# Spreading and throttling the expert scatter and gather DMAs across the layer's schedule, and reordering the last attention store against the next block's loads

A Trainium2 kernel in raw Bass, reviewed for correctness before it was run.

## The reference

~~~python
import numpy as np
import jax
import jax.numpy as jnp
def _softmax(x, axis=-1):
    return jax.nn.softmax(x, axis=axis)
def _gelu(x):
    return jax.nn.gelu(x, approximate=True)
def _silu(x):
    return jax.nn.silu(x)
def _sigmoid(x):
    return jax.nn.sigmoid(x)
def _layernorm(x, axis=-1, eps=1e-05):
    m = jnp.mean(x, axis=axis, keepdims=True)
    v = jnp.var(x, axis=axis, keepdims=True)
    return (x - m) / jnp.sqrt(v + eps)
def _scatter_add(tgt, idx, src, axis=0):
    return tgt.at[idx].add(src)
def _segment_sum(src, seg, n):
    return jax.ops.segment_sum(src, seg, n)
kernel_name = 'mk_sandwich_d1_jaxref_r4_3895c6'
def setup_inputs(seed: int=0):
    np.random.seed(seed)
    _w = jnp.asarray
    def _L0_attn_setup():
        import jax, jax.numpy as jnp
        import numpy as np
        import math
        B, S, D = (4, 512, 256)
        H = 16
        HD = D // H
        DL = 64
        LAMBDA_DECAY = 0.01
        key = jax.random.key(seed)
        ks = jax.random.split(key, 8)
        sc = lambda fan_in: 1.0 / math.sqrt(fan_in)
        return {'x': jax.random.normal(ks[0], (B, S, D), dtype=jnp.float32), 'W_q': jax.random.normal(ks[1], (D, D), dtype=jnp.float32) * sc(D), 'W_k': jax.random.normal(ks[2], (D, D), dtype=jnp.float32) * sc(D), 'W_v': jax.random.normal(ks[3], (D, D), dtype=jnp.float32) * sc(D), 'W_o': jax.random.normal(ks[4], (D, D), dtype=jnp.float32) * sc(D), 'W_down_kv': jax.random.normal(ks[5], (D, DL), dtype=jnp.float32) * sc(D), 'W_up_k': jax.random.normal(ks[6], (DL, D), dtype=jnp.float32) * sc(DL), 'W_up_v': jax.random.normal(ks[7], (DL, D), dtype=jnp.float32) * sc(DL)}
    _L0_attn_in = _L0_attn_setup()
    def _L0_ffn_setup():
        import jax, jax.numpy as jnp
        import numpy as np
        HIDDEN = 256
        N_ROUTED = 16
        N_SHARED = 2
        TOP_K = 2
        MID_R = HIDDEN // 4
        MID_S = HIDDEN // 2
        key = jax.random.key(seed)
        ks = jax.random.split(key, 8)
        s = 0.02
        return {'x': jax.random.normal(ks[0], (2, 256, HIDDEN), dtype=jnp.float32), 'router_w': jax.random.normal(ks[1], (HIDDEN, N_ROUTED), dtype=jnp.float32) * s, 'wg_r': jax.random.normal(ks[2], (N_ROUTED, HIDDEN, MID_R), dtype=jnp.float32) * s, 'wu_r': jax.random.normal(ks[3], (N_ROUTED, HIDDEN, MID_R), dtype=jnp.float32) * s, 'wd_r': jax.random.normal(ks[4], (N_ROUTED, MID_R, HIDDEN), dtype=jnp.float32) * s, 'wg_s': jax.random.normal(ks[5], (N_SHARED, HIDDEN, MID_S), dtype=jnp.float32) * s, 'wu_s': jax.random.normal(ks[6], (N_SHARED, HIDDEN, MID_S), dtype=jnp.float32) * s, 'wd_s': jax.random.normal(ks[7], (N_SHARED, MID_S, HIDDEN), dtype=jnp.float32) * s}
    _L0_ffn_in = _L0_ffn_setup()
    _d = {'L0_attn_x': _L0_attn_in['x'], 'L0_attn_W_q': _L0_attn_in['W_q'], 'L0_attn_W_k': _L0_attn_in['W_k'], 'L0_attn_W_v': _L0_attn_in['W_v'], 'L0_attn_W_o': _L0_attn_in['W_o'], 'L0_attn_W_down_kv': _L0_attn_in['W_down_kv'], 'L0_attn_W_up_k': _L0_attn_in['W_up_k'], 'L0_attn_W_up_v': _L0_attn_in['W_up_v'], 'L0_ffn_router_w': _L0_ffn_in['router_w'], 'L0_ffn_wg_r': _L0_ffn_in['wg_r'], 'L0_ffn_wu_r': _L0_ffn_in['wu_r'], 'L0_ffn_wd_r': _L0_ffn_in['wd_r'], 'L0_ffn_wg_s': _L0_ffn_in['wg_s'], 'L0_ffn_wu_s': _L0_ffn_in['wu_s'], 'L0_ffn_wd_s': _L0_ffn_in['wd_s']}
    _x0 = _d['L0_attn_x']
    _d['L0_attn_x'] = jax.random.normal(jax.random.fold_in(jax.random.key(seed), 1), (2, 2048, 256), dtype=_x0.dtype)
    del _x0
    return _d
def reference(L0_attn_x, L0_attn_W_q, L0_attn_W_k, L0_attn_W_v, L0_attn_W_o, L0_attn_W_down_kv, L0_attn_W_up_k, L0_attn_W_up_v, L0_ffn_router_w, L0_ffn_wg_r, L0_ffn_wu_r, L0_ffn_wd_r, L0_ffn_wg_s, L0_ffn_wu_s, L0_ffn_wd_s):
    def _L0_attn_ref(x, W_q, W_k, W_v, W_o, W_down_kv, W_up_k, W_up_v):
        import jax, jax.numpy as jnp
        import numpy as np
        import math
        B, S, D = (4, 512, 256)
        H = 16
        HD = D // H
        DL = 64
        LAMBDA_DECAY = 0.01
        b, s, d = x.shape
        q = x @ W_q
        k = x @ W_k
        v = x @ W_v
        latent_kv = (k + v) @ W_down_kv
        k_rec = (latent_kv @ W_up_k).reshape(b, s, H, HD).transpose(0, 2, 1, 3)
        v_rec = (latent_kv @ W_up_v).reshape(b, s, H, HD).transpose(0, 2, 1, 3)
        qh = q.reshape(b, s, H, HD).transpose(0, 2, 1, 3)
        scores = jnp.einsum('bhqd,bhkd->bhqk', qh, k_rec) / math.sqrt(d)
        t = jnp.arange(s, dtype=jnp.float32)
        decay = jnp.exp(-LAMBDA_DECAY * jnp.abs(t[:, None] - t[None, :]))
        scores = scores * decay[None, None, :, :]
        attn = jax.nn.softmax(scores, axis=-1)
        out = jnp.einsum('bhqk,bhkd->bhqd', attn, v_rec)
        out = out.transpose(0, 2, 1, 3).reshape(b, s, d)
        return out @ W_o
    def _L0_ffn_ref(x, router_w, wg_r, wu_r, wd_r, wg_s, wu_s, wd_s):
        import jax, jax.numpy as jnp
        import numpy as np
        HIDDEN = 256
        N_ROUTED = 16
        N_SHARED = 2
        TOP_K = 2
        MID_R = HIDDEN // 4
        MID_S = HIDDEN // 2
        orig_shape = x.shape
        flat = x.reshape(-1, orig_shape[-1])
        gs = jnp.einsum('td,ndm->tnm', flat, wg_s)
        us = jnp.einsum('td,ndm->tnm', flat, wu_s)
        out = jnp.einsum('tnm,nmd->td', jax.nn.silu(gs) * us, wd_s)
        logits = (flat @ router_w).astype(jnp.float32)
        probs = jax.nn.softmax(logits, axis=-1)
        weights, indices = jax.lax.top_k(probs, TOP_K)
        weights = weights / (weights.sum(axis=-1, keepdims=True) + 1e-09)
        weights = weights.astype(x.dtype)
        comb = jnp.sum(jax.nn.one_hot(indices, N_ROUTED, dtype=x.dtype) * weights[..., None], axis=1)
        g = jnp.einsum('td,edm->tem', flat, wg_r)
        u = jnp.einsum('td,edm->tem', flat, wu_r)
        h = jax.nn.silu(g) * u
        h = h * comb[:, :, None]
        out = out + jnp.einsum('tem,emd->td', h, wd_r)
        return out.reshape(orig_shape)
    x = L0_attn_x
    x = x + _layernorm(_L0_attn_ref(_layernorm(x, axis=-1), L0_attn_W_q, L0_attn_W_k, L0_attn_W_v, L0_attn_W_o, L0_attn_W_down_kv, L0_attn_W_up_k, L0_attn_W_up_v), axis=-1)
    x = x + _layernorm(_L0_ffn_ref(_layernorm(x, axis=-1), L0_ffn_router_w, L0_ffn_wg_r, L0_ffn_wu_r, L0_ffn_wd_r, L0_ffn_wg_s, L0_ffn_wu_s, L0_ffn_wd_s), axis=-1)
    return x
_drawn_inputs = setup_inputs
def setup_inputs(seed=0):
    import zlib
    import numpy as np
    out = dict(_drawn_inputs(seed))
    spreads = {}
    factors = {}
    for name, (base, spread) in spreads.items():
        noise = np.random.default_rng([zlib.crc32(name.encode()), seed]).standard_normal(out[name].shape)
        drawn = base * np.exp(spread * noise) if base else spread * noise
        out[name] = jnp.asarray(drawn.astype(out[name].dtype))
    for name, factor in factors.items():
        out[name] = (out[name] * factor).astype(out[name].dtype)
    return out
~~~

## The kernel before

This version passed the check below.

Parts that the change does not touch are left out, as marked.

~~~python
import numpy as np
import concourse.bass as bass
from concourse import mybir
from contextlib import ExitStack
F32 = mybir.dt.float32
U32 = mybir.dt.uint32
I32 = mybir.dt.int32
BF16 = mybir.dt.bfloat16
F32R = mybir.dt.float32r
ALU = mybir.AluOpType
ACT = mybir.ActivationFunctionType
AX = mybir.AxisListType
P = 128
B, S, D = 2, 2048, 256
T = B * S
H, HD = 16, 16
LAT = 64
DECAY = 0.01
KD = D // P
STRIP = 32
KT = S // P
CH = 512
QC = S // CH
CT = CH // P
NB = T // CH
NE, MR = 16, 64
NSH, MS = 2, 128
HT = (NSH * MS + NE * MR) // P
EPT = P // MR
LN_EPS = 1e-5
TOP_EPS = 1e-9
SAFE = 60.0
STACK_ROWS = 6 * HD
STACK_DMAS = 12
TILE_ROWS = 4 * HD
HALVES_DMAS = 16
BF16_ONES = float(np.array([0x3F803F80], np.uint32).view(np.float32)[0])
PRIME = 2
NT = 48
ROWS_X = NE * S
FLAGS = 936
def aligned(at):
    return (at + 31) // 32 * 32
def emit(nc, io):
    ctx = ExitStack()
    with ctx:
        sb = lambda n, s, d=F32: ctx.enter_context(nc.sbuf_tensor(n, s, d))
        given = []
        def sem(n):
            given.append(nc.alloc_semaphore(n))
# ... lines 51 to 65 left out
        ps = ctx.enter_context(nc.psum_tensor("ps", [P, 8, CH], F32))
        dram = lambda n, s: nc.dram_tensor(n, s, F32, kind="Internal").ap()
        attn_dram = dram("attn_dram", [T, D])
        halves_dram = nc.dram_tensor("halves_dram", [4, B * H, HD, 2, S], F32, kind="Internal").ap()
        xs_dram = [dram(f"xs_dram{b}", [ROWS_X, D]) for b in range(B)]
        y_dram = [dram(f"y_dram{b}", [NT * P, D]) for b in range(B)]
        parts_dram = nc.dram_tensor("parts_dram", [4, 3, B * H, HD, S], BF16, kind="Internal").ap()
# ... lines 73 to 79 left out
        with nc.If(beyond == 1):
# ... lines 81 to 83 left out
            common["sem"] = lambda n: nc.alloc_semaphore("s_" + n)
# ... lines 85 to 95 left out
def chunk_at(c):
    return slice(c * CH, (c + 1) * CH) if isinstance(c, int) else bass.ds(c * CH, CH)
def store_parts(sp, parts_dram, part, rows, cols, which, done):
    for a in range(2):
        dst = parts_dram[2 * which + a].rearrange("i h d s -> i (h d) s")[:, rows, cols]
        sp.dma_start(dst.rearrange("i r s -> r i s"), part[:, which, a]).then_inc(done, 16)
def load_stack(sp, stack, parts_dram, m, par, done):
    for kind in range(4):
        src = parts_dram[kind].rearrange("i h d s -> i (h d) s")[:, bass.ds(m * HD, HD)]
        for pt, row, count in ((0, 0, 3), (1, 3, 2), (2, 5, 1)):
            parts = src[pt:pt + 1].to_broadcast([count, HD, S]) if kind < 2 else src[0:count]
            sp.dma_start(stack[row * HD:(row + count) * HD, par, kind, :], parts).then_inc(done, 16)
def store_halves(sp, halves_dram, part, rows, c, which, done):
    at = (c % 2) * (S // 2) + (c // 2) * CH if which == 0 else c * CH
    cols = slice(at, at + CH) if isinstance(at, int) else bass.ds(at, CH)
    for a in range(2):
        dst = halves_dram[2 * which + a].rearrange("h d i s -> (h d) i s")[rows, :, cols]
        sp.dma_start(dst, part[:, which, a]).then_inc(done, 16)
def load_halves(sp, K_st, Q_st, halves_dram, m, par, done):
    for a in range(2):
        keys = halves_dram[2 + a].rearrange("h d i s -> (h d) i s")[bass.ds(m * HD, HD)]
        queries = halves_dram[a].rearrange("h d i s -> (h d i) s")[bass.ds(m * 2 * HD, 2 * HD)]
        for g in range(2):
            for i in range(2):
                at = g * TILE_ROWS + 2 * HD * i
                src = keys[:, i:i + 1, :].to_broadcast([HD, 2, S])
                sp.dma_start(K_st[at:at + 2 * HD, par, a, :].bitcast(F32), src).then_inc(done, 16)
                src = queries[:, g * (S // 2):(g + 1) * (S // 2)]
                sp.dma_start(Q_st[at:at + 2 * HD, par, a, :].bitcast(F32), src).then_inc(done, 16)
def prologue(nc, io, sem, ident, xT, V_all, decay, small, w_qk, w_unit, K_st, Q_st, work, ps, halves_dram, **_):
    w_k = carve(work, 0, KD, D)
# ... lines 127 to 159 left out
    with nc.Block() as block:
# ... lines 161 to 204 left out
        def _(dve):
# ... lines 206 to 227 left out
            for n in range(NB):
                dve.wait_ge(x_in[n % 4], 16 * (n // 4 + 1))
                for j in range(CT):
                    i = nc.vector.bn_stats(bn[:, n, j], xin[:, n % 4, j])
                i.then_inc(stats, 1)
                dve.wait_ge(stats, n + 1)
                for j in range(CT):
                    i = nc.vector.bn_aggr(mv[:, n, j], bn[:, n, j])
                i.then_inc(aggr, 1)
                dve.wait_ge(aggr, n + 1)
                nc.vector.tensor_scalar(neg_mean[:, n], mv[:, n, :, 0], -1.0, None, ALU.mult)
                nc.vector.tensor_scalar(ve[:, n], mv[:, n, :, 1], LN_EPS, None, ALU.add).then_inc(var_eps, 1)
                if n == 1:
                    dve.wait_ge(eff_ps, 1)
# ... lines 242 to 326 left out
def attention(nc, sem, ident, xT, V_all, decay, small, w_qk, w_unit, K_st, Q_st, work, ps, attn_dram, halves_dram, first_block, **_):
# ... lines 328 to 340 left out
    FALL, RISE = 0, 1
    ACC = 6
# ... lines 343 to 348 left out
    NSTEP = KT
    HALF = S // 2
    NHALF = 2 * NSTEP
    NPAIR = B * H // 2
    PPU = P // HD // 2
    SCALE = 1.0 / D ** 0.5
    PREPS = 2 * (NPAIR - PPU)
# ... lines 356 to 388 left out
    with nc.Block() as block:
        @block.sync
        def _(sp):
            def store_att(it):
                wait(sp, "att_sb", 2 * it + 2)
                dst = attn_dram.rearrange("(b t p) (u d) -> b u p t d", b=B, p=P, d=2 * HD)
                sp.dma_start(dst[bass.ds(it // (H // 2), 1), bass.ds(it % (H // 2), 1)].rearrange("b u p t d -> p (b u t) d"), att).then_inc(s_["att_out"], 16)
            def pair(it, prep, first, last):
                for par in range(2):
                    n = it * 2 + par
                    end = last and par
                    if par == 1 and prep:
                        for which in range(2):
                            wait(sp, "prep_sb", 2 * it + which + 1)
                            store_halves(sp, halves_dram, part, bass.ds((it // PPU + 1) * P, P), it % PPU, which, s_[f"out{which}"])
                    if not end:
                        wait(sp, "sc_ps", n * NHALF)
                        if not first or par:
                            for which in range(2):
                                wait(sp, f"out{which}", (it + par) // PPU * (32 * QC))
                        load_halves(sp, K_st, Q_st, halves_dram, n + 1, 1 - par, s_[f"stk{1 - par}"])
                    if par == 0 and not first:
                        store_att(it - 1)
                    if end:
                        wait(sp, "att_out", 16 * H // 2)
                        wait(sp, "w", NPAIR - PPU)
                        wait(sp, "proj_ps", PREPS)
                        wait(sp, "prep_sb", PREPS)
                        first_block["sync"](sp)
                        wait(sp, "sc_ps", n * NHALF)
                        first_block["weights"](sp, 0)
            pairs(sp, pair)
            wait(sp, "sc_ps", B * H * NHALF)
            first_block["weights"](sp, 1)
            store_att(NPAIR - 1)
            first_block["next_block"](sp)
        @block.gpsimd
        def _(pool):
            first_block["gpsimd_start"](pool)
            prime(pool, "vg", "w", "att_out", "stk0", "stk1", "out0", "out1")
            def values(m, par):
                nc.gpsimd.tensor_copy(Vg[:, par, :, 0:HD], V_all[:, bass.ds(m, 1)].rearrange("p o k d -> p (o k) d")).then_inc(s_["vg"], 1)
            def weights(half):
                nc.gpsimd.tensor_copy(w_unit[:, :, :, :], w_qk[:, :, :, bass.ds(half * P, P)]).then_inc(s_["w"], 1)
            nc.gpsimd.memset(Vg, 0.0).then_inc(vg_set, 1)
            pool.wait_ge(vg_set, 1)
            nc.gpsimd.memset(Vg.rearrange("p a k c -> p (a k) c")[:, :, HD:HD + 1], 1.0).then_inc(vg_set, 1)
            pool.wait_ge(vg_set, 2)
            values(0, 0)
            def pair(it, prep, first, last):
                for par in range(2):
                    n = it * 2 + par
                    if par == 0 and prep:
                        wait(pool, "proj_ps", 2 * it)
# ... lines 443 to 446 left out
                    else:
                        wait(pool, "prep_sb", PREPS)
                        nc.gpsimd.tensor_tensor(after_bd, bound[:, 0:1], bound[:, 1:2], ALU.mult)
                        nc.gpsimd.partition_all_reduce(bound_all, bound, P, bass.bass_isa.ReduceOp.max).then_inc(bd_all, 1)
                        first_block["first_factors"](pool, 0)
                        first_block["second_factors"](pool, 0)
            pairs(pool, pair)
        @block.vector
        def _(dve):
# ... lines 456 to 490 left out
            def set_flag():
                dve.wait_ge(bd_all, 1)
                nc.vector.tensor_tensor(bound_new[:, 0:1], bound_all[:, 0:1], bound_all[:, 1:2], ALU.mult).then_inc(bd_link, 1)
                dve.wait_ge(bd_link, 1)
                nc.vector.tensor_scalar(flags[:, 0:1], bound_new[:, 0:1], SAFE, None, ALU.is_gt).then_inc(flag, 1)
            def pair(it, prep, first, last):
                for par in range(2):
# ... lines 498 to 622 left out
def prologue_shifted(nc, io, sem, ident, xT, V_all, decay, small, w_qk, w_unit, stack, part, work, ps, parts_dram, **_):
# ... lines 624 to 656 left out
    with nc.Block() as block:
# ... lines 658 to 708 left out
        def _(dve):
# ... lines 710 to 735 left out
            for n in range(NB):
                dve.wait_ge(x_in[n % 4], 16 * (n // 4 + 1))
                for j in range(CT):
                    i = nc.vector.bn_stats(bn[:, n, j], xin[:, n % 4, j])
                i.then_inc(stats, 1)
                dve.wait_ge(stats, n + 1)
                for j in range(CT):
                    i = nc.vector.bn_aggr(mv[:, n, j], bn[:, n, j])
                i.then_inc(aggr, 1)
                dve.wait_ge(aggr, n + 1)
                nc.vector.tensor_scalar(neg_mean[:, n], mv[:, n, :, 0], -1.0, None, ALU.mult)
                nc.vector.tensor_scalar(ve[:, n], mv[:, n, :, 1], LN_EPS, None, ALU.add).then_inc(var_eps, 1)
                if n == 1:
                    dve.wait_ge(eff_ps, 1)
# ... lines 750 to 834 left out
def attention_shifted(nc, sem, ident, xT, V_all, decay, small, w_qk, w_unit, stack, part, work, ps, attn_dram, parts_dram, first_block, **_):
# ... lines 836 to 854 left out
    QL, QU, KL, KU = range(4)
    ACC = 6
# ... lines 857 to 863 left out
    NSTEP = KT
    HALF = S // 2
    NHALF = 2 * NSTEP
    NPAIR = B * H // 2
    PPU = P // HD // 2
    ROWS = 6 * HD
    SCALE = 1.0 / D ** 0.5
# ... lines 871 to 907 left out
    with nc.Block() as block:
        @block.sync
        def _(sp):
            def store_att(it):
                wait(sp, "att_sb", 2 * it + 2)
                dst = attn_dram.rearrange("(b t p) (u d) -> b u p t d", b=B, p=P, d=2 * HD)
                sp.dma_start(dst[bass.ds(it // (H // 2), 1), bass.ds(it % (H // 2), 1)].rearrange("b u p t d -> p (b u t) d"), att).then_inc(s_["att_out"], 16)
            def shift_rows(m, par):
                wait(sp, "mx_link", 4 * (m + 1))
# ... lines 917 to 921 left out
            def pair(it, prep, first, last):
                for par in range(2):
# ... lines 924 to 932 left out
                        store_att(it - 1)
                    if end:
                        wait(sp, "att_out", 16 * H // 2)
                        wait(sp, "w", NPAIR - PPU)
                        wait(sp, "proj_ps", 2 * (NPAIR - PPU))
                        wait(sp, "prep_sb", 2 * (NPAIR - PPU))
                        first_block["sync"](sp)
                        wait(sp, "sc_ps", n * NHALF)
                        first_block["weights"](sp, 0)
                    if par == 0 and prep:
                        for which in range(2):
                            wait(sp, "prep_sb", 2 * it + which + 1)
                            store_parts(sp, parts_dram, part, bass.ds((it // PPU + 1) * P, P), chunk_at(it % PPU), which, s_[f"out{which}"])
                    if not end:
                        guarded(sp, it + par, lambda: shift_rows(n + 1, 1 - par), {"mx_rows": 6 * 16})
            pairs(sp, pair)
            wait(sp, "sc_ps", B * H * NHALF)
            first_block["weights"](sp, 1)
            store_att(NPAIR - 1)
            first_block["next_block"](sp)
        @block.gpsimd
        def _(pool):
            first_block["gpsimd_start"](pool)
            prime(pool, "dg", "bd_all", "vg", "w", "att_out", "stk0", "stk1", "out0", "out1", "mx_rows")
            def values(m, par):
                nc.gpsimd.tensor_copy(Vg[:, par, :, 0:HD], V_all[:, bass.ds(m, 1)].rearrange("p o k d -> p (o k) d")).then_inc(s_["vg"], 1)
            def weights(half):
                nc.gpsimd.tensor_copy(w_unit[:, :, :, :], w_qk[:, :, :, bass.ds(half * P, P)]).then_inc(s_["w"], 1)
            def bounds(slot):
                wait(pool, "bd", slot + 1)
                nc.gpsimd.tensor_tensor(after_bd, bound[:, 0:1], bound[:, 1:2], ALU.mult)
                nc.gpsimd.partition_all_reduce(bound_all, bound, P, bass.bass_isa.ReduceOp.max).then_inc(s_["bd_all"], 1)
            bounds(0)
            wait(pool, "bd_all", 1)
            nc.gpsimd.memset(Vg, 0.0).then_inc(vg_set, 1)
            pool.wait_ge(vg_set, 1)
            nc.gpsimd.memset(Vg.rearrange("p a k c -> p (a k) c")[:, :, HD:HD + 1], 1.0).then_inc(vg_set, 1)
            pool.wait_ge(vg_set, 2)
# ... lines 971 to 996 left out
        def _(dve):
            first_block["vector_start"](dve)
            prime(dve, *"proj_free prep_link prep_sb o_sb rden_sb att_sb d_sb mx_mul mx_red mx_all mx_neg mx_link mx_part z_add bd bd_link flag".split())
            def prepare(c, which, k, bank):
                at = slice(c * CH, (c + 1) * CH) if isinstance(c, int) else bass.ds(c * CH, CH)
                pt = part[:, which]
                wait(dve, "prep_sb", k)
# ... lines 1004 to 1017 left out
            def set_flag(slot):
# ... lines 1019 to 1021 left out
                at = flags[:, slot:slot + 1] if isinstance(slot, int) else flags[:, bass.ds(slot, 1)]
                nc.vector.tensor_scalar(at, bound_new[:, 0:1], SAFE, None, ALU.is_gt).then_inc(s_["flag"], 1)
            def normalise(m, par):
                wait(dve, "pv_done", (m + 1) * NSTEP)
# ... lines 1026 to 1043 left out
            def maxima(m, par, bank):
# ... lines 1045 to 1054 left out
                wait(dve, "mx_all", m + 1)
                nc.vector.tensor_scalar(mneg[:, 0:KT], mneg[:, 0:KT], -1.0, None, ALU.mult).then_inc(s_["mx_neg"], 1)
                wait(dve, "mxT_ps", m + 1)
                if not isinstance(m, int) or m:
# ... lines 1059 to 1238 left out
def layer(nc, io, sem, ident, xT, V_all, decay, small, w_qk, w_unit, stack, part, work, ps, attn_dram, xs_dram, y_dram, attend, **rest):
    SG, SU, DOWN, GU, TR, R = 0, 1, (2, 3), (4, 7), 5, 6
# ... lines 1241 to 1281 left out
    aT, hid_s = carve(work, 15360, KD, CH), carve(work, 16384, NSH, CH)
    yg = [xT[:, par, 0:CT * 2 * D].rearrange("p (j i d) -> p j i d", j=CT, i=2) for par in range(2)]
    tail = part[:, :, :, :, :].rearrange("p a b i c -> p (a b i c)").bitcast(F32)
    y, xn0, x1b = (carve(tail, i * CT * D, CT, D) for i in range(3))
    xn = [xn0, x1b]
    AFTER_ATT = 1088
# ... lines 1288 to 1303 left out
    put_sb, get_sb, tab_sb = sem("f_put_sb"), sem("f_get_sb"), sem("f_tab_sb")
    put_done = [sem(f"put_done{i}") for i in range(2)]
    sg_ps, su_ps, silu_sb, hid_sb, sd_ps, zs_sb = (sem("f_" + n) for n in ("sg_ps", "su_ps", "silu_sb", "hid_sb", "sd_ps", "zs_sb"))
    xs_in = [sem(f"xs_in{i}") for i in range(3)]
    tr_ps, tr_sb, gu_ps, gate_sb, wb_sb, hr_sb, hT_ps, hT_sb, dn_ps, y_done = (sem("f_" + n) for n in (
        "tr_ps", "tr_sb", "gu_ps", "gate_sb", "wb_sb", "hr_sb", "hT_ps", "hT_sb", "dn_ps", "y_done"))
    y_out = [sem(f"y_out{i}") for i in range(2)]
    yg_in = [sem(f"yg_in{i}") for i in range(2)]
    first_sb, sum_sb, ve3, rs3, sh3, zn_sb, res_sb = (sem("f_" + n) for n in ("first_sb", "sum_sb", "ve3", "rs3", "sh3", "zn_sb", "res_sb"))
    out_done = [sem(f"out_done{i}") for i in range(2)]
    def need(eng, s, v):
        if v > 0:
            eng.wait_ge(s, v)
    by_block = lambda ap: ap.rearrange("(n j p) d -> p n j d", j=CT, p=P)
    a_dram = by_block(attn_dram)
    x_dram = by_block(io["L0_attn_x"].rearrange("b s d -> (b s) d"))
    out_dram = by_block(io["out"].rearrange("b s d -> (b s) d"))
    tiles_at = lambda n: slice(n * CT, (n + 1) * CT)
    x1_of = lambda r: x1b if r == 0 else x1[:, tiles_at(r), :]
    NP = NT // 2
    ORDER = [("T1", 1), ("LA", 2), ("EX", 0), ("KX", 0), ("Y", 1), ("TP", 0, 0), ("TP", 0, 1), ("RK", 0), ("U", 0, 0), ("PL", 0), ("CA", 0),
             ("S1", 1), ("U", 0, 1), ("N1", 1, 0), ("N1", 1, 1), ("LX", 2), ("H", 0, 0), ("S2", 1), ("H", 0, 1), ("N2", 1)]
    ORDER += [("SC", 0, j) for j in range(CT)]
    for r in (1, 2):
        ORDER += [("T1", r + 1), ("LA", r + 2), ("D", r - 1, 0), ("Y", r + 1), ("Z", r - 1, 0), ("T2", r), ("D", r - 1, 1), ("S1", r + 1),
                  ("LG", r), ("Z", r - 1, 1), ("N1", r + 1, 0), ("N1", r + 1, 1), ("LX", r + 2), ("U", r, 0), ("EX", r), ("U", r, 1), ("S2", r + 1),
                  ("TP", r, 0), ("TP", r, 1), ("H", r, 0), ("RK", r), ("H", r, 1), ("N2", r + 1), ("PL", r), ("CA", r)]
        ORDER += [("SC", r, j) for j in range(CT)]
    ORDER += [("T2", 3), ("T1", 4), ("LA", 5), ("LG", 3), ("D", 2, 0), ("EX", 3), ("Z", 2, 0), ("Y", 4), ("D", 2, 1), ("TP", 3, 0), ("TP", 3, 1),
              ("RK", 3), ("Z", 2, 1), ("S1", 4), ("PL", 3), ("SC", 3, 0), ("N1", 4, 0), ("N1", 4, 1), ("LX", 5), ("SC", 3, 1)]
    ORDER += [("T1", 5), ("LA", 6), ("S2", 4), ("U", 3, 0), ("TB", 0, 0), ("Y", 5), ("N2", 4), ("SC", 3, 2), ("H", 3, 0), ("T2", 4), ("U", 3, 1), ("S1", 5),
              ("TB", 0, 1), ("TB", 0, 2), ("LG", 4), ("N1", 5, 0), ("N1", 5, 1), ("LX", 6), ("SC", 3, 3), ("H", 3, 1), ("TB", 0, 3), ("EX", 4), ("D", 3, 0), ("S2", 5),
              ("Z", 3, 0), ("FE", 0), ("D", 3, 1), ("TP", 4, 0), ("TP", 4, 1), ("Z", 3, 1), ("RK", 4), ("N2", 5), ("PL", 4), ("CA", 4)]
    ORDER += [("SC", 4, j) for j in range(CT)]
    for r, i in ((5, -1), (6, 5)):
        ORDER += [("T1", r + 1), ("LA", r + 2), ("P", 0, i), ("T2", r), ("FR", 0, 2 * r - 10), ("P", 0, i + 1), ("LG", r), ("Y", r + 1), ("EX", r), ("FR", 0, 2 * r - 9),
                  ("P", 0, i + 2), ("S1", r + 1), ("P", 0, i + 3), ("TP", r, 0), ("N1", r + 1, 0), ("P", 0, i + 4),
                  ("TP", r, 1), ("RK", r), ("N1", r + 1, 1), ("LX", r + 2), ("P", 0, i + 5), ("PL", r), ("S2", r + 1), ("CA", r), ("N2", r + 1)]
        ORDER += [("SC", r, j) for j in range(CT)]
    ORDER += [("T2", 7), ("P", 0, 11), ("LG", 7), ("P", 0, 12), ("EX", 7), ("P", 0, 13), ("TP", 7, 0), ("P", 0, 14), ("TP", 7, 1), ("RK", 7), ("P", 0, 15), ("PL", 7)]
    ORDER += [("SC", 7, j) for j in range(CT)]
    ORDER += [("P", 0, 16), ("TB", 1, 0), ("P", 0, 17), ("TB", 1, 1), ("P", 0, 18), ("TB", 1, 2), ("P", 0, 19), ("TB", 1, 3), ("P", 0, 20), ("FR", 1, 0), ("P", 0, 21),
              ("FR", 1, 1), ("P", 0, 22), ("FR", 1, 2), ("P", 0, 23), ("FE", 1), ("FR", 1, 3), ("U", 4, 0), ("P", 0, 24), ("H", 4, 0), ("P", 0, 25), ("U", 4, 1)]
    behind = {i: [] for i in range(-1, NP + 2)}
    behind[-1] += [("H", 4, 1)]
    behind[0] += [("D", 4, 0), ("Z", 4, 0)]
    behind[1] += [("D", 4, 1), ("Z", 4, 1)]
    behind[-1] += [("GA", 0), ("GA", 1)]
    for n, i in enumerate((5, 9, 13, 16)):
        for k in range(4):
            behind[i + k].append(("SM", n, k))
        behind[i + 4] += [("ST", n, 0)]
        behind[i + 5] += [("ST", n, 1), ("F3", n)]
        if n < 2:
            behind[i + 5].append(("GA", n + 2))
        behind[i + 6].append(("N3", n, 0))
        behind[i + 7].append(("N3", n, 1))
        behind[i + 8].append(("AD", n))
    for i in range(-1, NP + 2):
        ORDER += [("P", 1, i)] + behind[i]
    sums = lambda n: [("SM", n, k) for k in range(4)]
    stats = lambda n: [("ST", n, 0), ("ST", n, 1)]
    norm = lambda n: [("N3", n, 0), ("N3", n, 1)]
    ORDER += [("GA", 4), ("GA", 5), ("U", 5, 0), ("H", 5, 0), ("U", 5, 1), ("H", 5, 1), ("U", 6, 0), ("D", 5, 0), ("D", 5, 1), ("Z", 5, 0), ("Z", 5, 1), ("U", 6, 1)]
    ORDER += sums(4) + [("H", 6, 0)] + stats(4) + [("F3", 4), ("GA", 6), ("U", 7, 0), ("H", 6, 1), ("D", 6, 0)] + norm(4) + [("D", 6, 1), ("Z", 6, 0), ("Z", 6, 1), ("U", 7, 1)]
    ORDER += sums(5) + [("H", 7, 0), ("AD", 4)] + stats(5) + [("F3", 5), ("GA", 7), ("H", 7, 1), ("D", 7, 0), ("D", 7, 1)] + norm(5) + [("Z", 7, 0), ("Z", 7, 1)]
    ORDER += sums(6) + [("AD", 5)] + stats(6) + [("F3", 6)] + norm(6)
    ORDER += sums(7) + stats(7) + [("F3", 7), ("AD", 6)] + norm(7) + [("AD", 7)]
    uses = {"T1": (T1, T1 + 1), "Y": (Y, Y + 1), "T2": (T2, T2 + 1), "LG": (LG,), "RK": (RK,)}
    sequence = [(0, u) for u in range(RK)]
    for what, n, *_ in ORDER:
        sequence += [(n, u) for u in uses.get(what, ())]
    turn = {ru: i for i, ru in enumerate(sequence)}
    PAIRED = turn[(6, T1)]
    def up_banks(r, h):
        if h == 0 or r == 4:
            return SG, SU
        return (GU[0], DOWN[0]) if r < 4 else GU
    def down_banks(r):
        return (SG, SU) if r <= 4 else (TR, R) if r == 6 else DOWN
    def copies(i):
        return sum(u < LG for _, u in sequence[:i])
    def copied(eng, r, use):
        eng.wait_ge(r_cp, copies(turn[(r, use)] + 1))
    def taken(eng, i):
        need(eng, r_cp, copies(i))
        need(eng, r_dv, i - copies(i))
    def bank_of(i):
        if i < RK:
            return R
        return (R, TR if i < PAIRED else SG)[i % 2]
    def load_attention(sp, m):
        need(sp, r_ps, turn[(m - 1, T1 + 1)] + 1 if m else 0)
        if m == 4:
            sp.wait_ge(*att_stored)
        sp.dma_start(at_in, a_dram[:, m]).then_inc(a_in, 16)
    def load_x(sp, m):
        need(sp, x1_sb, m)
        sp.dma_start(x_in, x_dram[:, m]).then_inc(xr_in, 16)
    def router(pe, r, use):
        i = turn[(r, use)]
        taken(pe, i - 1 if i > RK and i != PAIRED else i)
        if i == PAIRED:
            pe.wait_ge(zs_sb, 2 * 4)
        bank = ps[:, bank_of(i)]
        if use == T1:
            pe.wait_ge(a_in, r * 16 + 16)
        if use == Y:
            copied(pe, r, T1 + 1)
        if use == T2:
            pe.wait_ge(xn_sb, r + 1)
        if use == LG:
            copied(pe, r, T2 + 1)
        if use == RK:
            pe.wait_ge(both_sb, r + 1)
        if use < Y:
            for j in range(CT):
                m = nc.tensor.transpose(bank[:, j * P:(j + 1) * P], at_in[:, j, use * P:(use + 1) * P], ident[:, :])
        elif use < T2:
            for j in range(2):
                at = (2 * (use - Y) + j) * P
                for k in range(KD):
                    m = nc.tensor.matmul(bank[:, j * D:(j + 1) * D], aT[:, k, at:at + P], w_o[:, k], start=k == 0, stop=k == KD - 1)
        elif use < LG:
            k = use - T2
            for j in range(CT):
# ... lines 1430 to 1465 left out
    def second_norm(act, r):
# ... lines 1467 to 1469 left out
        if r >= 2:
            act.wait_ge(put_done[r % 2], 128 * (r // 2))
        for j in range(CT):
            i_ = nc.scalar.activation(xn[r % 2][:, j], x1_of(r)[:, j], ACT.Identity, bias=shift2[:, j:j + 1], scale=rstd[1][:, j:j + 1])
# ... lines 1474 to 1523 left out
    def logits_less_max(dve, r):
        bank = ps[:, bank_of(turn[(r, LG)]), 0:CT * NE].rearrange("p (j e) -> p j e", j=CT)
        dve.wait_ge(r_ps, turn[(r, LG)] + 1)
        link(dve, nc.vector.tensor_reduce(lmax, bank, AX.X, ALU.max))
        need(dve, ex_sb, r)
# ... lines 1529 to 1561 left out
    def place(dve, r):
        bank = ps[:, bank_of(turn[(r, RK)])]
        dve.wait_ge(r_ps, turn[(r, RK)] + 1)
        if r % 4 == 3:
            link(dve, nc.vector.tensor_copy(load_of, bank[:, CT * NE:(CT + 1) * NE]))
# ... lines 1567 to 1620 left out
    def rows_of_tokens(dve, b):
# ... lines 1622 to 1624 left out
        link(dve, nc.vector.tensor_tensor(last, last, over, ALU.mult))
        nc.vector.tensor_tensor(get_at[:, at], gap, last, ALU.add).then_inc(get_sb, 1)
    def sync_first(sp):
        load_attention(sp, 0)
# ... lines 1629 to 1639 left out
    CONSTANTS = 8 * 16
# ... lines 1641 to 1685 left out
    def first_norm_and_sum(dve, r):
        first_norm(dve, r)
        first_sum(dve, r)
    first_block = dict(sync=sync_first, next_block=sync_next, weights=sync_weights, gpsimd_start=gpsimd_start, gpsimd=gpsimd_first,
                       vector_start=nothing, vector=vector_first, tensor_start=nothing, tensor=tensor_first,
                       scalar_start=nothing, scalar=scalar_first, constants=constants_in, router=router, copy_out=copy_out,
                       first_statistics=first_statistics, first_norm=first_norm_and_sum, second_statistics=second_statistics,
                       second_norm=second_norm, first_factors=first_factors, second_factors=second_factors, T1=T1, Y=Y, T2=T2, LG=LG)
    att_stored = attend(nc=nc, io=io, sem=sem, ident=ident, xT=xT, V_all=V_all, decay=decay, small=small, w_qk=w_qk, w_unit=w_unit,
                        stack=stack, part=part, work=work, ps=ps, attn_dram=attn_dram, first_block=first_block, **rest)
    def pair_no(b, i):
        return b * NP + i
    PAIRS = B * NP
    with nc.Block() as block:
        @block.sync
        def _(sp):
            rows = {}
            def fetch(b, i):
                if not 0 <= i < NP:
                    return
                g = pair_no(b, i)
# ... lines 1707 to 1712 left out
                if i == 0:
                    for par in range(2):
                        sp.wait_ge(put_done[par], 128 * 2 * (b + 1))
                need(sp, tr_ps, g - 2)
                for a in range(2):
                    sp.dma_start(xs[:, g % 3, a], xs_dram[b][bass.ds(rows[i % 2][a], P), :]).then_inc(xs_in[g % 3], 16)
            def keep(b, i):
                if not 0 <= i < NP:
                    return
                g = pair_no(b, i)
                sp.wait_ge(y_done, g + 1)
                sp.dma_start(y_dram[b][2 * i * P:2 * (i + 1) * P, :].rearrange("(a p) d -> p a d", p=P), y_sb[:, g % 2]).then_inc(y_out[g % 2], 16)
            def store(n):
                sp.wait_ge(res_sb, n + 1)
                sp.dma_start(out_dram[:, n], res[n % 2]).then_inc(out_done[n % 2], 16)
            for what, n, *at in ORDER:
                if what == "LA" and n < NB:
                    load_attention(sp, n)
                elif what == "LX" and n < NB:
                    load_x(sp, n)
                elif what == "FE":
                    for i in range(3):
                        fetch(n, i)
                elif what == "P":
                    if at[0] >= 0:
                        fetch(n, at[0] + 3)
                    keep(n, at[0] - 2)
                elif what == "AD":
                    store(n)
            for par in range(2):
                sp.wait_ge(out_done[par], 16 * NB // 2)
        @block.gpsimd
        def _(pool):
            def scatter(r, j):
                if j == 0:
                    pool.wait_ge(zero_in, 16 * B)
                    pool.wait_ge(put_sb, r + 1)
                    pool.wait_ge(xn_sb, r + 1)
                for i in range(2):
                    at = put_at[:, r * CT + j, i:i + 1]
                    nc.gpsimd.indirect_dma_start(xs_dram[r // 4], bass.IndirectOffsetOnAxis(ap=at, axis=0), xn[r % 2][:, j], None).then_inc(put_done[r % 2], 16)
            def gather(n):
                b = n // 4
                if n % 4 == 0:
                    pool.wait_ge(get_sb, b + 1)
                    for par in range(2):
                        pool.wait_ge(y_out[par], 16 * NP // 2 * (b + 1))
                need(pool, sum_sb, 2 * (n - 1))
                for j in range(CT):
                    for i in range(2):
                        at = get_at[:, n * CT + j, i:i + 1]
                        nc.gpsimd.indirect_dma_start(yg[n % 2][:, j, i], None, y_dram[b], bass.IndirectOffsetOnAxis(ap=at, axis=0)).then_inc(yg_in[n % 2], 16)
            def third_factors(n):
                pool.wait_ge(ve3, n + 1)
                need(pool, zn_sb, n)
                nc.gpsimd.tensor_tensor(rstd[2], var[2], mhalf, ALU.pow).then_inc(rs3, 1)
                pool.wait_ge(rs3, n + 1)
                nc.gpsimd.tensor_tensor(shift3, neg_mean3, rstd[2], ALU.mult).then_inc(sh3, 1)
            for what, n, *at in ORDER:
                if what == "S1":
                    first_factors(pool, n)
                elif what == "S2":
                    second_factors(pool, n)
                elif what == "SC":
                    scatter(n, at[0])
                elif what == "GA":
                    gather(n)
                elif what == "F3":
                    third_factors(n)
        @block.scalar
        def _(act):
            experts = {}
            def silu(r, h):
                if r == 0 and h == 0:
                    act.wait_ge(*att_stored)
                act.wait_ge(sg_ps, 2 * r + h + 1)
                need(act, hid_sb, 2 * (r - 1) + h + 1 if r else 0)
                nc.scalar.activation(gate_s[h], ps[:, up_banks(r, h)[0]], ACT.Silu).then_inc(silu_sb, 1)
            def keep_sums(r, half):
                act.wait_ge(sd_ps, 2 * r + half + 1)
                dst = zs[:, r * CT + 2 * half:r * CT + 2 * half + 2]
                nc.scalar.copy(dst, ps[:, down_banks(r)[half]].rearrange("p (j d) -> p j d", j=2)).then_inc(zs_sb, 1)
            def slot(b, i):
                if 0 <= i < NP:
                    g = pair_no(b, i)
                    act.wait_ge(gu_ps, g + 1)
                    need(act, hr_sb, g - 1)
                    gates = ps[:, GU[g % 2], 0:2 * P].rearrange("p (a i m) -> p a i m", a=2, i=2)[:, :, 0]
                    nc.scalar.activation(gate_r[:, g % 2], gates, ACT.Silu).then_inc(gate_sb, 1)
# ... lines 1802 to 1804 left out
                    if i % 2 == 0:
                        _, values = nc.values_load_multi_w_load_instructions(exp_tab[0:1, b, 2 * i:2 * i + 4], engines=[mybir.EngineType.Activation],
                                                                             min_val=0, max_val=(NE - 1) * 2 * MR)
                        experts[i], experts[i + 1] = values[1], values[3]
                    need(act, dn_ps, g - 1)
                    nc.scalar.copy(w_b[MR:P, g % 2], w_dr[MR:P, bass.ds(experts[i] * 2, D)]).then_inc(wb_sb, 1)
                if 0 <= i - 2 < NP:
                    g = pair_no(b, i - 2)
                    act.wait_ge(dn_ps, g + 1)
                    need(act, y_out[g % 2], 16 * (g // 2))
                    nc.scalar.copy(y_sb[:, g % 2], ps[:, DOWN[0]:DOWN[1] + 1, 0:D]).then_inc(y_done, 1)
            def third_norm(n, half):
# ... lines 1817 to 1821 left out
                if half:
                    i_.then_inc(zn_sb, 1)
            for what, n, *at in ORDER:
                if what in ("T1", "Y", "T2"):
                    for use in uses[what]:
                        copy_out(act, n, use)
                elif what == "EX":
                    exps(act, n)
                elif what == "KX":
                    keep_x1(act, n)
                elif what == "N2":
                    second_norm(act, n)
                elif what == "U":
# ... lines 1835 to 1944 left out
        def _(dve):
# ... lines 1946 to 1967 left out
            def add_result(n, i, half):
                if i == 0 and half == 0:
                    dve.wait_ge(yg_in[n % 2], 128 * (n // 2 + 1))
                    dve.wait_ge(zs_sb, 2 * n + 2)
                if i:
                    dve.wait_ge(first_sb, 2 * n + half + 1)
                for j in (2 * half, 2 * half + 1):
                    t = n * CT + j
                    i_ = nc.vector.scalar_tensor_tensor(zs[:, t], yg[n % 2][:, j, i], wts[:, t, i:i + 1], zs[:, t], ALU.mult, ALU.add)
                i_.then_inc(sum_sb if i else first_sb, 1)
            def third_sums(n):
                dve.wait_ge(sum_sb, 2 * n + 2)
                need(dve, sh3, n)
                for j in range(CT):
# ... lines 1982 to 2049 left out
_INS = ["L0_attn_x", "L0_attn_W_q", "L0_attn_W_k", "L0_attn_W_v", "L0_attn_W_o", "L0_attn_W_down_kv", "L0_attn_W_up_k",
        "L0_attn_W_up_v", "L0_ffn_router_w", "L0_ffn_wg_r", "L0_ffn_wu_r", "L0_ffn_wd_r", "L0_ffn_wg_s", "L0_ffn_wu_s",
        "L0_ffn_wd_s"]
def constants():
# ... lines 2054 to 2061 left out
    route = np.concatenate([pack(above).view(np.float32), pack(np.ones((P, P))).view(np.float32), np.tile(line, (P, 1)).astype(np.float32)], axis=1)
    out = {"c_ident": np.eye(P), "c_decay": decay, "c_diag": np.stack([diag, diag.T]), "c_route": route, "c_zero": np.zeros((P, D))}
    return {k: np.ascontiguousarray(v, dtype=np.float32) for k, v in out.items()}
def kernel(**inputs):
# ... lines 2066 to 2071 left out
    for name, a in [(n, _np.ascontiguousarray(inputs[n])) for n in _INS] + list(constants().items()):
        arrays[f"in_{name}"] = a
        io[name] = nc.dram_tensor(f"in_{name}", a.shape, _mybir.dt.from_np(a.dtype), kind="ExternalInput").ap()
    io["out"] = nc.dram_tensor("out_0", (B, S, D), _mybir.dt.float32, kind="ExternalOutput").ap()
# ... lines 2076 to 2079 left out
~~~

## The change

The change keeps bursts of indirect DMAs on the GpSimd queue from crowding out the loads that feed the expert pairs. The gathers are cut into per-tile pieces, as the scatters already were, and the scatters of blocks 0 to 6 and the gathers of blocks 0 to 3 are spread through `ORDER`. A helper, `few_calls`, is meant to hold back each scatter, and each gather with n < 4, until the one two places earlier has finished, so that only about two of them are outstanding. At the end of both attention variants, the sync queue issues the next block's loads before it waits for the final attention tile.

~~~diff
--- before.py
+++ after.py
@@ -419,10 +419,10 @@
                         first_block["weights"](sp, 0)
             pairs(sp, pair)
             wait(sp, "sc_ps", B * H * NHALF)
             first_block["weights"](sp, 1)
+            first_block["next_block"](sp)
             store_att(NPAIR - 1)
-            first_block["next_block"](sp)
         @block.gpsimd
         def _(pool):
             first_block["gpsimd_start"](pool)
             prime(pool, "vg", "w", "att_out", "stk0", "stk1", "out0", "out1")
@@ -947,10 +947,10 @@
                         guarded(sp, it + par, lambda: shift_rows(n + 1, 1 - par), {"mx_rows": 6 * 16})
             pairs(sp, pair)
             wait(sp, "sc_ps", B * H * NHALF)
             first_block["weights"](sp, 1)
+            first_block["next_block"](sp)
             store_att(NPAIR - 1)
-            first_block["next_block"](sp)
         @block.gpsimd
         def _(pool):
             first_block["gpsimd_start"](pool)
             prime(pool, "dg", "bd_all", "vg", "w", "att_out", "stk0", "stk1", "out0", "out1", "mx_rows")
@@ -1321,53 +1321,50 @@
     tiles_at = lambda n: slice(n * CT, (n + 1) * CT)
     x1_of = lambda r: x1b if r == 0 else x1[:, tiles_at(r), :]
     NP = NT // 2
     ORDER = [("T1", 1), ("LA", 2), ("EX", 0), ("KX", 0), ("Y", 1), ("TP", 0, 0), ("TP", 0, 1), ("RK", 0), ("U", 0, 0), ("PL", 0), ("CA", 0),
-             ("S1", 1), ("U", 0, 1), ("N1", 1, 0), ("N1", 1, 1), ("LX", 2), ("H", 0, 0), ("S2", 1), ("H", 0, 1), ("N2", 1)]
-    ORDER += [("SC", 0, j) for j in range(CT)]
+             ("S1", 1), ("U", 0, 1), ("N1", 1, 0), ("N1", 1, 1), ("LX", 2), ("H", 0, 0), ("S2", 1), ("H", 0, 1), ("N2", 1), ("SC", 0, 0), ("SC", 0, 1)]
     for r in (1, 2):
         ORDER += [("T1", r + 1), ("LA", r + 2), ("D", r - 1, 0), ("Y", r + 1), ("Z", r - 1, 0), ("T2", r), ("D", r - 1, 1), ("S1", r + 1),
-                  ("LG", r), ("Z", r - 1, 1), ("N1", r + 1, 0), ("N1", r + 1, 1), ("LX", r + 2), ("U", r, 0), ("EX", r), ("U", r, 1), ("S2", r + 1),
-                  ("TP", r, 0), ("TP", r, 1), ("H", r, 0), ("RK", r), ("H", r, 1), ("N2", r + 1), ("PL", r), ("CA", r)]
-        ORDER += [("SC", r, j) for j in range(CT)]
-    ORDER += [("T2", 3), ("T1", 4), ("LA", 5), ("LG", 3), ("D", 2, 0), ("EX", 3), ("Z", 2, 0), ("Y", 4), ("D", 2, 1), ("TP", 3, 0), ("TP", 3, 1),
+                  ("SC", r - 1, 2), ("SC", r - 1, 3), ("LG", r), ("Z", r - 1, 1), ("N1", r + 1, 0), ("N1", r + 1, 1), ("LX", r + 2), ("U", r, 0), ("EX", r), ("U", r, 1), ("S2", r + 1),
+                  ("TP", r, 0), ("TP", r, 1), ("H", r, 0), ("RK", r), ("H", r, 1), ("N2", r + 1), ("PL", r), ("CA", r), ("SC", r, 0), ("SC", r, 1)]
+    ORDER += [("SC", 2, 2), ("SC", 2, 3), ("T2", 3), ("T1", 4), ("LA", 5), ("LG", 3), ("D", 2, 0), ("EX", 3), ("Z", 2, 0), ("Y", 4), ("D", 2, 1), ("TP", 3, 0), ("TP", 3, 1),
               ("RK", 3), ("Z", 2, 1), ("S1", 4), ("PL", 3), ("SC", 3, 0), ("N1", 4, 0), ("N1", 4, 1), ("LX", 5), ("SC", 3, 1)]
     ORDER += [("T1", 5), ("LA", 6), ("S2", 4), ("U", 3, 0), ("TB", 0, 0), ("Y", 5), ("N2", 4), ("SC", 3, 2), ("H", 3, 0), ("T2", 4), ("U", 3, 1), ("S1", 5),
               ("TB", 0, 1), ("TB", 0, 2), ("LG", 4), ("N1", 5, 0), ("N1", 5, 1), ("LX", 6), ("SC", 3, 3), ("H", 3, 1), ("TB", 0, 3), ("EX", 4), ("D", 3, 0), ("S2", 5),
-              ("Z", 3, 0), ("FE", 0), ("D", 3, 1), ("TP", 4, 0), ("TP", 4, 1), ("Z", 3, 1), ("RK", 4), ("N2", 5), ("PL", 4), ("CA", 4)]
-    ORDER += [("SC", 4, j) for j in range(CT)]
+              ("Z", 3, 0), ("FE", 0), ("D", 3, 1), ("TP", 4, 0), ("TP", 4, 1), ("Z", 3, 1), ("RK", 4), ("N2", 5), ("PL", 4), ("CA", 4), ("SC", 4, 0), ("SC", 4, 1)]
     for r, i in ((5, -1), (6, 5)):
         ORDER += [("T1", r + 1), ("LA", r + 2), ("P", 0, i), ("T2", r), ("FR", 0, 2 * r - 10), ("P", 0, i + 1), ("LG", r), ("Y", r + 1), ("EX", r), ("FR", 0, 2 * r - 9),
-                  ("P", 0, i + 2), ("S1", r + 1), ("P", 0, i + 3), ("TP", r, 0), ("N1", r + 1, 0), ("P", 0, i + 4),
-                  ("TP", r, 1), ("RK", r), ("N1", r + 1, 1), ("LX", r + 2), ("P", 0, i + 5), ("PL", r), ("S2", r + 1), ("CA", r), ("N2", r + 1)]
-        ORDER += [("SC", r, j) for j in range(CT)]
-    ORDER += [("T2", 7), ("P", 0, 11), ("LG", 7), ("P", 0, 12), ("EX", 7), ("P", 0, 13), ("TP", 7, 0), ("P", 0, 14), ("TP", 7, 1), ("RK", 7), ("P", 0, 15), ("PL", 7)]
+                  ("P", 0, i + 2), ("S1", r + 1), ("SC", r - 1, 2), ("SC", r - 1, 3), ("P", 0, i + 3), ("TP", r, 0), ("N1", r + 1, 0), ("P", 0, i + 4),
+                  ("TP", r, 1), ("RK", r), ("N1", r + 1, 1), ("LX", r + 2), ("P", 0, i + 5), ("PL", r), ("S2", r + 1), ("CA", r), ("N2", r + 1), ("SC", r, 0), ("SC", r, 1)]
+    ORDER += [("SC", 6, 2), ("SC", 6, 3), ("T2", 7), ("P", 0, 11), ("LG", 7), ("P", 0, 12), ("EX", 7), ("P", 0, 13), ("TP", 7, 0), ("P", 0, 14), ("TP", 7, 1), ("RK", 7), ("P", 0, 15), ("PL", 7)]
     ORDER += [("SC", 7, j) for j in range(CT)]
     ORDER += [("P", 0, 16), ("TB", 1, 0), ("P", 0, 17), ("TB", 1, 1), ("P", 0, 18), ("TB", 1, 2), ("P", 0, 19), ("TB", 1, 3), ("P", 0, 20), ("FR", 1, 0), ("P", 0, 21),
               ("FR", 1, 1), ("P", 0, 22), ("FR", 1, 2), ("P", 0, 23), ("FE", 1), ("FR", 1, 3), ("U", 4, 0), ("P", 0, 24), ("H", 4, 0), ("P", 0, 25), ("U", 4, 1)]
     behind = {i: [] for i in range(-1, NP + 2)}
     behind[-1] += [("H", 4, 1)]
     behind[0] += [("D", 4, 0), ("Z", 4, 0)]
     behind[1] += [("D", 4, 1), ("Z", 4, 1)]
-    behind[-1] += [("GA", 0), ("GA", 1)]
-    for n, i in enumerate((5, 9, 13, 16)):
+    behind[NP + 2] = []
+    for n, i in enumerate((6, 10, 14, 18)):
+        for j in range(CT):
+            behind[4 * n + j - 1].append(("GA", n, j))
         for k in range(4):
             behind[i + k].append(("SM", n, k))
         behind[i + 4] += [("ST", n, 0)]
         behind[i + 5] += [("ST", n, 1), ("F3", n)]
-        if n < 2:
-            behind[i + 5].append(("GA", n + 2))
         behind[i + 6].append(("N3", n, 0))
         behind[i + 7].append(("N3", n, 1))
         behind[i + 8].append(("AD", n))
     for i in range(-1, NP + 2):
         ORDER += [("P", 1, i)] + behind[i]
+    gathers = lambda n: [("GA", n, j) for j in range(CT)]
     sums = lambda n: [("SM", n, k) for k in range(4)]
     stats = lambda n: [("ST", n, 0), ("ST", n, 1)]
     norm = lambda n: [("N3", n, 0), ("N3", n, 1)]
-    ORDER += [("GA", 4), ("GA", 5), ("U", 5, 0), ("H", 5, 0), ("U", 5, 1), ("H", 5, 1), ("U", 6, 0), ("D", 5, 0), ("D", 5, 1), ("Z", 5, 0), ("Z", 5, 1), ("U", 6, 1)]
-    ORDER += sums(4) + [("H", 6, 0)] + stats(4) + [("F3", 4), ("GA", 6), ("U", 7, 0), ("H", 6, 1), ("D", 6, 0)] + norm(4) + [("D", 6, 1), ("Z", 6, 0), ("Z", 6, 1), ("U", 7, 1)]
-    ORDER += sums(5) + [("H", 7, 0), ("AD", 4)] + stats(5) + [("F3", 5), ("GA", 7), ("H", 7, 1), ("D", 7, 0), ("D", 7, 1)] + norm(5) + [("Z", 7, 0), ("Z", 7, 1)]
+    ORDER += gathers(4) + gathers(5) + [("U", 5, 0), ("H", 5, 0)] + behind[NP + 2] + [("U", 5, 1), ("H", 5, 1), ("U", 6, 0), ("D", 5, 0), ("D", 5, 1), ("Z", 5, 0), ("Z", 5, 1), ("U", 6, 1)]
+    ORDER += sums(4) + [("H", 6, 0)] + stats(4) + [("F3", 4)] + gathers(6) + [("U", 7, 0), ("H", 6, 1), ("D", 6, 0)] + norm(4) + [("D", 6, 1), ("Z", 6, 0), ("Z", 6, 1), ("U", 7, 1)]
+    ORDER += sums(5) + [("H", 7, 0), ("AD", 4)] + stats(5) + [("F3", 5)] + gathers(7) + [("H", 7, 1), ("D", 7, 0), ("D", 7, 1)] + norm(5) + [("Z", 7, 0), ("Z", 7, 1)]
     ORDER += sums(6) + [("AD", 5)] + stats(6) + [("F3", 6)] + norm(6)
     ORDER += sums(7) + stats(7) + [("F3", 7), ("AD", 6)] + norm(7) + [("AD", 7)]
     uses = {"T1": (T1, T1 + 1), "Y": (Y, Y + 1), "T2": (T2, T2 + 1), "LG": (LG,), "RK": (RK,)}
     sequence = [(0, u) for u in range(RK)]
@@ -1742,27 +1739,35 @@
             for par in range(2):
                 sp.wait_ge(out_done[par], 16 * NB // 2)
         @block.gpsimd
         def _(pool):
+            def few_calls(done, k):
+                k -= 2
+                if k >= 0:
+                    n = k // (2 * CT)
+                    pool.wait_ge(done[n % 2], 16 * (2 * CT * (n // 2) + k % (2 * CT) + 1))
             def scatter(r, j):
                 if j == 0:
                     pool.wait_ge(zero_in, 16 * B)
                     pool.wait_ge(put_sb, r + 1)
                     pool.wait_ge(xn_sb, r + 1)
                 for i in range(2):
+                    few_calls(put_done, 2 * CT * r + 2 * j + i)
                     at = put_at[:, r * CT + j, i:i + 1]
                     nc.gpsimd.indirect_dma_start(xs_dram[r // 4], bass.IndirectOffsetOnAxis(ap=at, axis=0), xn[r % 2][:, j], None).then_inc(put_done[r % 2], 16)
-            def gather(n):
+            def gather(n, j):
                 b = n // 4
-                if n % 4 == 0:
+                if n % 4 == 0 and j == 0:
                     pool.wait_ge(get_sb, b + 1)
                     for par in range(2):
                         pool.wait_ge(y_out[par], 16 * NP // 2 * (b + 1))
-                need(pool, sum_sb, 2 * (n - 1))
-                for j in range(CT):
-                    for i in range(2):
-                        at = get_at[:, n * CT + j, i:i + 1]
-                        nc.gpsimd.indirect_dma_start(yg[n % 2][:, j, i], None, y_dram[b], bass.IndirectOffsetOnAxis(ap=at, axis=0)).then_inc(yg_in[n % 2], 16)
+                if j == 0:
+                    need(pool, sum_sb, 2 * (n - 1))
+                for i in range(2):
+                    if n < 4:
+                        few_calls(yg_in, 2 * CT * n + 2 * j + i)
+                    at = get_at[:, n * CT + j, i:i + 1]
+                    nc.gpsimd.indirect_dma_start(yg[n % 2][:, j, i], None, y_dram[b], bass.IndirectOffsetOnAxis(ap=at, axis=0)).then_inc(yg_in[n % 2], 16)
             def third_factors(n):
                 pool.wait_ge(ve3, n + 1)
                 need(pool, zn_sb, n)
                 nc.gpsimd.tensor_tensor(rstd[2], var[2], mhalf, ALU.pow).then_inc(rs3, 1)
@@ -1775,9 +1780,9 @@
                     second_factors(pool, n)
                 elif what == "SC":
                     scatter(n, at[0])
                 elif what == "GA":
-                    gather(n)
+                    gather(n, at[0])
                 elif what == "F3":
                     third_factors(n)
         @block.scalar
         def _(act):
~~~

## The check

The check is the build for the chip, then a run in the instruction-level simulator with its race detector on. The run must end, and the outputs must be finite and agree with the reference within bounds. The ways it can end:

A. it passes
B. a data race: two accesses to the same memory (SBUF, PSUM or DRAM) that nothing orders, a PSUM bank conflict among them
C. a semaphore race: a wait that different increments can meet, or an increment or clear that is not ordered with a wait and can change what the wait sees
D. deadlock or hang: instructions wait on each other for ever, whether the build finds the cycle, the simulator stops, or the run times out
E. NaN or inf turns up in an output or on the way
F. wrong values: finite, but they differ from the reference by more than the check allows
G. a read of memory that was never written or still holds another tile's data, or an access out of bounds
H. the build refuses the kernel: no space, an operand or instruction that the hardware rules do not allow, or a check of the builder such as low-precision accumulation
I. the chip stops the program with an error

## The review, before the run

**Schedule order.** Each engine walks the same `ORDER`, so a dependency must not form a cycle across queues.
- The scatters still run in order of r and j. They go (0,0..1), (0,2..3), (1,0..1) and so on up to (7,0..3), so the `k` passed to `few_calls` is the true issue index.
- `second_norm(r)` waits for `put_done[r % 2]` at `128 * (r // 2)` before it overwrites `xn[r % 2]`. `N2(2)` needs all of SC 0, and its last two pieces come earlier in the r=1 section. The same holds for `N2(3)` to `N2(7)`. `FE` still follows SC 3 and SC 7.
- `put_at` is indexed by `r * CT + j`, so a delayed scatter does not see another block's rows.

**Gathers.**
- `GA(n, j)` sits in `behind[4 * n + j - 1]`, which covers -1 to 14. SM starts at 6, 10, 14 and 18.
- `GA(2,0)` at 7 waits for `sum_sb` at 2, which DVE supplies at 9. `GA(3,0)` at 11 waits for 4, supplied at 13. GpSimd stalls, but DVE needs nothing queued behind that stall.
- `F3(0)` is appended to `behind[11]` before `GA(3,0)`, so `ST(1)` at 14 can obtain `sh3`. `F3(1)` at 15 needs `N3(0,1)` at 13. There is no cycle.
- `yg[n % 2]` reuse is covered by `need(pool, sum_sb, 2 * (n - 1))` at j=0, and the later j follow in program order.
- `AD(3)` falls at 18+8=26=`NP + 2`. That key is created and then emitted after `H(5,0)`, before `AD(4)`.

**Attention tail.**
- `store_att(NPAIR - 1)` now follows `next_block`. If `sync_next` waited for `att_stored`, this would hang; its body is not shown.
- The visible users of `att_stored` are `load_attention` at m == 4 and the first `silu`, both in the later block.
- Early loads of block 1 read batch 0 rows, while the last store writes batch 1 rows.

**Semaphore counts in `few_calls`.** This place deserves the least trust.
- Before the change, every visible wait on `put_done` or `yg_in` was for a whole group: `128 * (r // 2)`, `128 * 2 * (b + 1)` or `128 * (n // 2 + 1)`. No DMA of the next group could increment that semaphore until the previous total had been awaited.
- The new wait is `pool.wait_ge(done[n % 2], 16 * (2 * CT * (n // 2) + k % (2 * CT) + 1))`.
- At SC(0,1), i=0, k is 2 and the helper waits for `put_done[0] >= 16`. DMAs 0 and 1 are both outstanding on `put_done[0]`, and together they can raise it to 32. Sixteen may come from DMA 0, from DMA 1, or from a mixture.
- The next call waits for 32 while DMAs 1 and 2 are outstanding, with up to 48 issued. The pattern repeats within each group of eight. It occurs again on `yg_in` for n < 4.
- Only the wait for the last DMA of a group, for example 128 with eight issued, is unambiguous.
- The Trainium skill's DMA page says that two in-flight DMAs sharing one semaphore can satisfy an earlier DMA's count. It asks for one semaphore per in-flight slot, and says one queue does not order completions.
- Data safety does not depend on these waits, because buffer reuse still uses full counts. Wrong values are therefore unlikely. A detector that checks which increments meet a wait would still object at the first such wait. It passes if the detector treats GpSimd-queue completions as ordered.

**Numerics, shapes and the build.** Arithmetic, tile shapes and access patterns are unchanged. The new waits are ordinary instructions.

Chances: A 31%, B 5%, C 50%, D 7%, E 1%, F 2%, G 1%, H 2%, I 1%.

Forecast: C

## The result

The version failed with a semaphore race.

~~~text
SemaphoreRace: Pool (I-6487) waits for semaphore $162 put_done0 >= 16, which can be met by Pool (I-6481) (incremented it to 16) and also by Pool (I-6484) (incremented it to 32): on hardware the wait may pass after either.
~~~

## The repair

A later version passed the same check. Against the failing version:

~~~diff
--- before.py
+++ after.py
@@ -1735,19 +1735,19 @@
                         fetch(n, at[0] + 3)
                     keep(n, at[0] - 2)
                 elif what == "AD":
                     store(n)
             for par in range(2):
                 sp.wait_ge(out_done[par], 16 * NB // 2)
         @block.gpsimd
         def _(pool):
             def few_calls(done, k):
-                k -= 2
+                k -= 1
                 if k >= 0:
                     n = k // (2 * CT)
                     pool.wait_ge(done[n % 2], 16 * (2 * CT * (n // 2) + k % (2 * CT) + 1))
             def scatter(r, j):
                 if j == 0:
                     pool.wait_ge(zero_in, 16 * B)
                     pool.wait_ge(put_sb, r + 1)
                     pool.wait_ge(xn_sb, r + 1)
                 for i in range(2):
~~~

## Why

**The fault.** The helper `few_calls` makes GpSimd wait for the indirect DMA two places back, using a count on a semaphore that, except at a group's edge, the DMA one place back also increments:

- `k -= 2`
- `pool.wait_ge(done[n % 2], 16 * (2 * CT * (n // 2) + k % (2 * CT) + 1))`

All eight scatters of a block r add 16 to the same `put_done[r % 2]`.

**How the message arises.**

1. `SC(0, 0)` issues two DMAs. Calls 0 and 1 give negative `k` after the subtraction, so neither waits. Both increment `put_done[0]`: the detector counts the first to 16 (I-6481) and the second to 32 (I-6484).
2. `SC(0, 1)` with i = 0 calls `few_calls(put_done, 2)`. Now k = 0 and n = 0, so the wait is `put_done[0] >= 16`. No other call yields 16 on that semaphore, because the next block on it (r = 2) starts at 144. This wait is I-6487.
3. Nothing orders the completions of the two DMAs. Either one's increments can meet the wait, which is what the tool reports; by the code and the skill page, so can a mixture of the two.

The same ambiguity holds for most later calls. A wait for 16(x+1) is made when x+2 DMAs of the group have been issued, for x = 0 to 6. Only x = 7, such as 128 with eight issued, needs every increment. The gathers with n < 4 use the same helper on `yg_in` and have the same pattern. The tool's report shows only the first case, so the later ones are reasoned, not run.

**The repair.** It changes one line, `k -= 2` to `k -= 1`. Before call K the queue now waits for DMA K-1. Within a group this is a wait for 16(x+1) with exactly x+1 DMAs issued, so it passes only when all of them have completed.

Group edges hold as well. Call 8 waits for `put_done[0] >= 128` with eight issued. Call 9 waits for `put_done[1] >= 16` with one issued. Call 17 waits for `put_done[0] >= 144` after the first eight on that semaphore are known to be complete and one more has been issued.

This cures the ambiguity instead of hiding it, because each count now identifies its DMA. The price is overlap: successive scatters, and successive gathers with n < 4, now run one at a time. The cost in time is not shown.

Another form would keep two in flight by splitting each of `put_done[r % 2]` and `yg_in[n % 2]` into two semaphores by call parity. The group waits such as `128 * (r // 2)` in `second_norm`, `128 * 2 * (b + 1)` in `fetch` and `128 * (n // 2 + 1)` in `add_result` would then have to be made on both halves with recounted totals (not run).

**What has nothing to do with it.**

- The new places of `SC` and `GA` in `ORDER`, the shifted sums and the move of `next_block` ahead of `store_att(NPAIR - 1)` stay in the repaired version, which passes.
- The ungated gathers with n >= 4 also stay. The printed code awaits them as whole groups, with `128 * (n // 2 + 1)`.

**Not settled.** Only this report of the failing run is shown, and it says nothing of the output values. The later version passed, but its outputs do not prove what the failing one would have computed.

## On a chip

Probably no wrong results: the ambiguous waits only pace further indirect DMAs, while readers and buffer reuse wait for whole-group counts on `put_done`, `yg_in` and `sum_sb`. The Trainium skill's DMA page says the early completions of a later DMA can fill the count of an earlier one on a shared semaphore, so on a chip the wait could pass before the intended DMA had finished; had data relied on it, stale bytes could have followed. That rests on the skill page and the code; no chip run is shown.

## The review in hindsight

The review was right and named the very wait that the tool reported: `SC(0,1)` with i = 0, waiting for `put_done[0] >= 16`. The deciding step was to set the value waited for beside the number of DMAs already issued on that semaphore: 16 wanted, 32 possible. It then found that only the last wait of a group is unambiguous, and it carried the pattern over to `yg_in`.

On this wait it left one condition open, "It passes if the detector treats GpSimd-queue completions as ordered". The run settles that: the detector does not treat them as ordered. The skill page's statement that one queue does not order DMA completions, which the review had already cited, pointed the same way.

The other places it examined, namely the new order in `ORDER`, the `AD(3)` key at `NP + 2` and the reordering of `next_block`, remain in the repaired version, which passes.

## What to carry to other kernels

When a change adds a wait on part of a DMA group, compare the value waited for with the sum of all increments that can have been issued on that semaphore by the time the wait ends. If more can have been issued than the wait needs, the count may not say which DMA finished, even when all were issued from one queue. Wait for everything issued so far, or give each in-flight slot its own semaphore, as the Trainium skill's DMA page advises.
